# A change to a kernel

A Trainium2 kernel in raw Bass. Each change is traced through the code before it is run; then its result is given, and at the end why.

## The inputs

The reference program's inputs, by name, type and shape:

~~~text
x: float32 [2, 1024, 256]
ctx_768: float32 [2, 64, 192]
L0_xattn_Wq: float32 [256, 256]
L0_xattn_bq: float32 [256]
L0_xattn_Wk: float32 [192, 256]
L0_xattn_bk: float32 [256]
L0_xattn_Wv: float32 [192, 256]
L0_xattn_bv: float32 [256]
L0_xattn_W1: float32 [256, 512]
L0_xattn_b1: float32 [512]
L0_xattn_W2: float32 [512, 256]
L0_xattn_b2: float32 [256]
L0_ffn_wi: float32 [1024, 256]
L0_ffn_bi: float32 [1024]
L0_ffn_wo: float32 [256, 1024]
L0_ffn_bo: float32 [256]
L0_ffn_lora_A: float32 [8, 16, 256]
L0_ffn_lora_B: float32 [8, 1024, 16]
L0_ffn_gate_w: float32 [8, 256]
L0_ffn_gate_b: float32 [8]
L1_xattn_Wq: float32 [256, 256]
L1_xattn_bq: float32 [256]
L1_xattn_Wk: float32 [192, 256]
L1_xattn_bk: float32 [256]
L1_xattn_Wv: float32 [192, 256]
L1_xattn_bv: float32 [256]
L1_ffn_weight: float32 [256, 256]
L1_ffn_disha: float32 [64, 256]
~~~

## The kernel

This version passes the check below. Parts that the changes do not touch are left out, as marked.

~~~python
import numpy as np
import concourse.bass as bass
import concourse.mybir as mybir
F32 = mybir.dt.float32
F32R = mybir.dt.float32r
U32 = mybir.dt.uint32
ALU = mybir.AluOpType
ACT = mybir.ActivationFunctionType
AX = mybir.AxisListType
P = 128
BATCH, SEQ, D = 2, 1024, 256
KEYS, DC = 64, 192
# ... lines 13 to 21 left out
KC = D // P
PAIRS = HEADS // 2
PW = 2 * HD
GPC = P // PW
MXW = 2 * HEADS
CK = DC // 2
NF1 = F1 // P
NFF = DFF // P
# ... lines 30 to 32 left out
SCALE = float(HD) ** -0.5
DPAIRS = PAIRS // 2
NDF = NFF // 2
NDH = NF1 // 2
# ... lines 37 to 49 left out
VROWS = [("vmask", D), ("bvrow0", D), ("ones_pair", PW), ("heads", KC * P)]
PASSING = [("bvrow1", D), ("wq1t", KC * D)]
BQ, B1, BI, BK0, BK1, BQ1 = 0, 2, 6, 14, 16, 18
def build(nc, io):
    sb = lambda name, shape, dt=F32: nc.alloc_sbuf_tensor(name, [shape[0], int(np.prod(shape[1:]))], dt)
# ... lines 55 to 86 left out
    XTF = pair("xtf", KC, KC * T)
# ... lines 88 to 115 left out
    v0 = sb("v0", [P, BATCH * D])
# ... lines 117 to 134 left out
    XINS, XMID, XG = (r3(xin, NT), r3(xin1, NT)), r3(xmid, NT), r3(xg, NT)
    x_of_block = lambda b: XINS[b == 1]
    XN = {j: r3(t, NT) for j, t in ((1, xn1), (2, xn2))}
    XTA = pair("xta", KC, KC * T)
    XT, Q32 = r3(xn1, KC), r3(qs, KC)
    SCALES = scales[:, :].rearrange("p (n t) -> p t n", t=NT)
    QU = pair("qu", KC, KC * T)
    OA = pair("oa", KC, KC * T)
# ... lines 143 to 146 left out
    HS, HS32 = (r3(hs_h, NF1), r3(hs_l, NF1)), r3(hs32, NF1)
    stack = sb("stack", [SROWS, PAIRS * T], F32R)
    QS = r3(stack, PAIRS, rows=SROWS)
    mx = sb("mx", [P, NT * MXW])
# ... lines 151 to 154 left out
    REC, O32 = r3(rec, KC), r3(o32, KC)
# ... lines 156 to 173 left out
    kv0 = temp("kv0", [CK, 2 * D + 2 * BATCH * 2 * KEYS])
    kv1 = temp("kv1", [CK, 2 * 2 * D])
    vrows = temp("vrows", [P, sum(n for _, n in VROWS)])
    vmask, bvrow0, ones_pair, heads32 = (views(vrows, VROWS)[n] for n, _ in VROWS)
# ... lines 178 to 182 left out
    kd_h, kd_l = temp("kd_h", [P, BATCH * KC * P], F32R), temp("kd_l", [P, BATCH * KC * P], F32R)
# ... lines 184 to 188 left out
    psT, psI, psS, psP = (nc.alloc_psum_tensor(n, [P, 1024], F32) for n in ("psT", "psI", "psS", "psP"))
    T_, I_, S_, P_ = (lambda k, t=t: t[:, 512 * k:512 * k + 512] for t in (psT, psI, psS, psP))
    FIRST_BANKS = (S_(0), S_(1), T_(0), T_(1))
    BANKS = (I_(0), I_(1), S_(0), S_(1))
    TURN, SCORES, ETS = (T_(0), S_(0)), (T_(1), S_(1)), (ET, ET_END)
    as32 = lambda ap: ap.bitcast(F32)
    x_v = io["x"].rearrange("(b p t) d -> b p t d", p=P, t=NT)
    out_v = io["out"].rearrange("(b p t) d -> b p t d", p=P, t=NT)
    S = sem
    block = nc.Block()
    with block:
        @block.sync
        def _(sp):
            def load_x(b):
                if b == 2:
                    sp.wait_ge(S("ln1_xh"), NT)
                    sp.wait_ge(S("xres"), 1)
                elif b > 2:
                    if b <= TURNED:
                        sp.wait_ge(S("ln1_xh"), b * NT)
                    else:
                        sp.wait_ge(S("ln1_st"), b * NT)
                    sp.wait_ge(S("xres"), b)
                sp.dma_start(x_of_block(b), x_v[b]).then_inc(S("x_in"), 16)
            def load_xt(b):
                if b == TURNED:
                    sp.wait_ge(S("ln1_T"), b)
                else:
                    sp.wait_ge(S("ln1_l"), b)
                sp.dma_start(xn1[:, :], io["xt"][b * P:(b + 1) * P, :]).then_inc(S("xt_in"), 16)
            def across(b):
                n = b - TURNED
                sp.wait_ge(S("ln1_rs"), b + 1)
                if n > 0:
                    sp.wait_ge(S("q32"), n * KC)
                sp.dma_start(dr_scales.rearrange("(p t) -> p t", p=P), lnst[1][4][:, :]).then_inc(S("scales_out"), 16)
                sp.wait_ge(S("scales_out"), (n + 1) * 16)
                sp.dma_start(scales[:, :], dr_scales.unsqueeze(0).broadcast_to([P, T])).then_inc(S("scales_in"), 16)
            def stack_q(b, r, groups=range(GPC)):
                half = (0, 1, 0)[r]
                sp.wait_ge(S("ql" if half else "qh"), (b + 1) * KC)
                for g in groups:
                    dst = stack[PW * r:PW * r + PW, :].rearrange("p (m g n) -> p m g n", m=KC, g=GPC)[:, :, g, :]
                    sp.dma_start(as32(dst), as32(QU[half][PW * g:PW * g + PW, :, :])).then_inc(S(f"qstack{r}"), 16)
            def keys_out(hl, b):
                sp.wait_ge(S("kd_h" if hl == 0 else "kd_l"), KC)
                at = slice(b * KC * P, (b + 1) * KC * P)
                sp.dma_start(dr_kd[hl][b], as32((kd_h, kd_l)[hl][:, at])).then_inc(S(f"kd_out{hl}"), 16)
            def keys_in(hl, r, b):
                dst = as32(ks[PW * r:PW * r + PW, b * KV_S:(b + 1) * KV_S])
                sp.dma_start(dst.rearrange("p (m g n) -> p m g n", g=GPC, n=P),
                             dr_kd[hl][b].rearrange("(g p) (m n) -> p m g n", g=GPC, n=P)).then_inc(S(f"ks{b}"), 16)
            def load(n):
# ... lines 242 to 252 stand in the diff
            load("wo")
            load("lb")
            sp.dma_start(late[:, :], io["late"]).then_inc(S("ld_late"), 16)
            sp.dma_start(passing[:, :], io["passing"]).then_inc(S("ld_passing"), 16)
            sp.dma_start(GWR[:, :, KEYS:KEYS + D], io["wc"].rearrange("p (c n) -> p c n", c=KC)).then_inc(S("ld_wc"), 16)
            for b in range(BATCH):
                keys_out(0, b)
                keys_out(1, b)
            sp.wait_ge(S("kd_out0"), 32)
            sp.wait_ge(S("kd_out1"), 32)
# ... lines 263 to 275 left out
            sp.wait_ge(S("x4"), NBLK + 1)
            sp.dma_start(out_v[NBLK - 1][:, 1, :], X4[:, 1, :]).then_inc(S("stored"), 16)
            sp.wait_ge(S("stored"), 16 * (NBLK + 1))
        @block.tensor
        def _(pe):
# ... lines 281 to 289 left out
            def passes(parts, chunks, pairs, start, stop):
                for a, b in pairs:
                    for i, (out, lhs, rhs) in enumerate(parts):
                        for k, c in enumerate(chunks):
                            last = mm(out, lhs(a, c), rhs(b, c), start=start and (a, b) == pairs[0] and i == 0 and k == 0,
                                      stop=stop and k == len(chunks) - 1, skip_group_check=True)
# ... lines 296 to 300 left out
            def transposes(j, b, bank):
                for t in range(NT):
                    pe.wait_ge(S(f"ln{j}_xh"), b * NT + t + 1)
                    for c in range(KC):
                        last = nc.tensor.transpose(bank[:, c * T + t * P:c * T + (t + 1) * P],
                                                   XN[j][:, t, c * P:(c + 1) * P], ident)
                last.then_inc(S(f"ln{j}_T"), 1)
            def split_in(j, b):
                pe.wait_ge(S(f"ln{j}_l"), b + 1)
            def a_queries(b, bank=P_(0)):
                if b == 0:
                    pe.wait_ge(S("lo_w"), 1)
                elif b == 1:
                    pe.wait_ge(S("mx"), NT)
                else:
                    pe.wait_ge(S("o32"), (b - 1) * KC + 1)
                if b == TURNED:
                    pe.wait_ge(S("centred"), 6)
                parts = [(bank[:, m * T:(m + 1) * T], w("wq", m * P), x_of(XTA)) for m in range(KC)]
                pe.wait_ge(S("ln1_h"), b + 1)
                passes(parts, range(KC), ((0, 0), (1, 0)), True, False)
                pe.wait_ge(S("ln1_l"), b + 1)
                passes(parts, range(KC), ((0, 1),), False, True).then_inc(S("q_ps"), 1)
            def a_row_scores(b, t, bank=S_):
                if t == 0:
                    pe.wait_ge(S("qh"), (b + 1) * KC)
                    if b == 0:
                        pe.wait_ge(S("kb0"), 1)
                    if b == BPB:
                        pe.wait_ge(S("tables"), 4)
                    if b == 1:
# ... lines 332 to 338 stand in the diff
                last.then_inc(S("row_sc"), 1)
            def a_max_transposes(b):
                pe.wait_ge(S("mx"), (b + 1) * NT)
                pe.wait_ge(S("x1"), b)
                nc.tensor.transpose(P_(1)[0:NT * MXW, 0:P], mx[:, :], ident).then_inc(S("mxT_ps"), 1)
            def first_max_transposes():
                pe.wait_ge(S("mx"), NT)
                pe.wait_ge(S("consts"), 2)
                for t in range(NT):
                    for g in range(GPC):
# ... lines 349 to 364 stand in the diff
                for m in range(KC):
                    for g in range(GPC):
                        rows = slice(PW * g, PW * g + PW)
                        last = mm(FIRST_BANKS[g][:, m * T:(m + 1) * T], heads[rows, m * P:(m + 1) * P],
                                  mxs[rows, :], start=False, stop=True, skip_group_check=True)
                last.then_inc(S("sc"), DPAIRS)
            def a_scores(b, d):
# ... lines 372 to 380 left out
                for k in range(2):
                    last = mm(S_(d % 2)[:, k * T:(k + 1) * T], KS[:, b // BPB * PAIRS + 2 * d + k, :],
                              QS[:, 2 * d + k, :], start=True, stop=True)
                last.then_inc(S("sc"), 1)
            def first_attend(m):
                if m == 0:
                    pe.wait_ge(S("v0_ready"), 2)
                for d in (2 * m, 2 * m + 1):
                    pe.wait_ge(S("ex"), d + 1)
                    for c in (2 * d, 2 * d + 1):
                        rows = slice(PW * (c % GPC), PW * (c % GPC) + PW)
                        mm(P_(m)[rows, 0:T], v0z[:, c * PW:(c + 1) * PW], EX[:, c, :], start=True, stop=True)
                        last = mm(P_(m)[rows, T:2 * T], ones_pair, EX[:, c, :], start=True, stop=True)
                last.then_inc(S("pv"), 1)
            def a_attend(b):
# ... lines 396 to 398 left out
                for c in range(PAIRS):
# ... lines 400 to 402 left out
                    for odd in range(2):
                        keys = slice(odd * KEYS, (odd + 1) * KEYS)
                        last = mm(P_(odd)[PW * g:PW * g + PW, m * T:(m + 1) * T], v0[keys, at + c * PW:at + (c + 1) * PW],
                                  EX[keys, c, :], start=True, stop=True)
                last.then_inc(S("pv"), 1)
            def a_hidden(b, u):
                if u == 0:
                    if b == 0:
                        pe.wait_ge(S("lo_w"), 2)
                    pe.wait_ge(S("oh"), (b + 1) * KC)
                parts = [(S_(u)[:, k * T:(k + 1) * T], w("w1", (2 * u + k) * P), x_of(OA)) for k in range(2)]
                passes(parts, range(KC), ((0, 0), (1, 0)), True, False)
                if u == 0:
                    pe.wait_ge(S("ol"), (b + 1) * KC)
                passes(parts, range(KC), ((0, 1),), False, True).then_inc(S("hs_ps"), 1)
            def a_out(b, half):
                if b == 0 and half == 0:
                    pe.wait_ge(S("lo_wp"), 1)
                parts = [(P_(1)[:, t * D:(t + 1) * D], x_of(HS, t * P, P), w("w2", 0, D)) for t in range(NT)]
                pe.wait_ge(S("hsh"), b * NDH + half + 1)
# ... lines 423 to 425 left out
                pe.wait_ge(S("hsl"), (b + 1) * NDH)
                passes(parts, range(NF1), ((1, 0),), False, True).then_inc(S("x1_ps"), 1)
            def f_gate(b, h):
                if b == 0:
                    pe.wait_ge(S("lo_w"), 4)
                if h is not None:
                    pe.wait_ge(S("ql"), (h + 1) * KC)
# ... lines 433 to 497 left out
            def c_scores(b, t):
# ... lines 499 to 502 left out
                three(T_(t)[:, 0:SY], x_of(XTC, t * P, P), folded_weights(b), range(KC)).then_inc(S("sc1_ps"), 1)
            def c_transpose(b):
                pe.wait_ge(S("y"), (b + 1) * NT)
                pe.wait_ge(S("ex1"), b + 1)
                nc.tensor.transpose(T_(1)[:, 0:P], sc1[:, :], ident).then_inc(S("ex1T"), 1)
            def c_attend(b):
# ... lines 509 to 512 left out
                for t in range(NT):
                    rows = slice(t * KEYS, (t + 1) * KEYS)
# ... lines 515 to 554 left out
            def values(out, w_at, b):
                for k in range(2):
                    o = CTXD + k * 2 * P + b * P
                    last = mm(out, kv0[:, o:o + P], w_at[:, k * D:(k + 1) * D], start=k == 0, stop=k == 1)
                return last
# ... lines 560 to 566 left out
            def constant_row():
                pe.wait_ge(S("crow"), 1)
                mm(S_(0)[:, 0:D], avg[:, 1:2].broadcast_to([P, P]), am[:, 0:D], start=True, stop=True).then_inc(
                    S("crow_ps"), 1)
            def keys1():
                pe.wait_ge(S("ld_kv1"), 16)
                for m in range(KC):
                    for k in range(2):
                        last = mm(I_(0)[:, m * P:(m + 1) * P], kv1[:, WK1 + k * D + m * P:WK1 + k * D + (m + 1) * P],
                                  a1[:, CTX + k * P:CTX + (k + 1) * P], start=k == 0, stop=k == 1)
                last.then_inc(S("kt1_ps"), 1)
            def values1():
                pe.wait_ge(S("ld_kv1"), 16)
                pe.wait_ge(S("ql"), 2 * KC)
# ... lines 581 to 600 left out
            def last_f_out(b):
                def high(t, u):
                    pe.wait_ge(S("hidh"), b * NDF + u + 1)
                    for c in range(2):
                        for f in (2 * u, 2 * u + 1):
                            mm(P_(t)[:, 0:D], HH[:, f, t * P:(t + 1) * P], (WH, WL)[c]["wo"][:, f, :],
                               start=c == 0 and f == 0, stop=False, skip_group_check=True)
                def low(t, chunks=range(NFF)):
                    for f in chunks:
                        if f % 2 == 0:
                            pe.wait_ge(S("hidl"), b * NDF + f // 2 + 1)
                        last = mm(P_(t)[:, 0:D], HL[:, f, t * P:(t + 1) * P], WH["wo"][:, f, :], start=False,
                                  stop=f == NFF - 1, skip_group_check=True)
                    if f == NFF - 1:
                        last.then_inc(S("x2_ps"), 1)
# ... lines 616 to 629 left out
            def filler(bank, count):
                for _ in range(count):
                    mm(bank[:, 0:T], zeros[:, 0:P], zeros[:, :], start=True, stop=True)
# ... lines 633 to 665 left out
            def body(a, f, c, h):
# ... lines 667 to 698 left out
                if C_ and H_:
                    a_queries(h)
                if f == 0:
                    pe.wait_ge(S("gw"), 1)
                    transposes(1, h, T_(1))
# ... lines 704 to 708 left out
                if H_ and not C_:
                    a_queries(h)
# ... lines 711 to 714 left out
                if H_:
                    a_row_scores(h, 0)
                if A_:
                    a_out(a, 1)
                if F_:
                    f_out(f, 0, low=False)
                if H_:
                    a_row_scores(h, 1)
                if F_:
                    f_out(f, 1, low=False)
# ... lines 725 to 728 left out
                if A_:
                    transposes(2, a, T_(1))
                if F_:
                    f_out(f, 0, high=False)
                    f_out(f, 1, high=False)
# ... lines 734 to 736 left out
                        if f == 0:
                            pe.wait_ge(S("vv_l"), 2)
                        c_turn(f)
                    f_base(a, 0)
                    f_base(a, 1)
                elif F_:
                    c_turn(f)
            def opening():
# ... lines 745 to 778 stand in the diff
                constant_parts()
                pe.wait_ge(S("kt1"), 1)
                values(I_(0)[:, 0:D], kv0, 1).then_inc(S("v0_ps"), 1)
                transposes(2, 0, T_(1))
                constant_row()
                folded_keys()
# ... lines 785 to 790 stand in the diff
            opening()
            for i in range(1, NBLK):
                body(i, i - 1, i - 2 if i >= 2 else None, i + 1 if i + 1 < NBLK else None)
            drain(NBLK - 1, NBLK - 2)
            end(NBLK - 1)
        @block.scalar
        def _(act):
            A = nc.scalar.activation
            def first_maxima():
                act.wait_ge(S("mxT_ps"), 1)
                A(mxs[:, :], P_(1)[:, 0:T], ACT.Identity).then_inc(S("mstack"), NT)
            def first_exps(m):
                act.wait_ge(S("sc"), DPAIRS)
                for g in range(GPC):
                    last = A(EX[:, m * GPC + g, :], FIRST_BANKS[g][:, m * T:(m + 1) * T], ACT.Exp, scale=SCALE)
                    if g % 2:
                        last.then_inc(S("ex"), 1)
            def normalise(j, b, src):
                act.wait_ge(S(f"ln{j}_nmr"), b + 1)
                for t in range(NT):
                    A(XN[j][:, t, :], src[:, t, :], ACT.Identity, scale=lnst[j][4][:, t:t + 1],
                      bias=lnst[j][5][:, t:t + 1]).then_inc(S(f"ln{j}_xh"), 1)
            def high(j, b, dst, bank):
                act.wait_ge(S(f"ln{j}_T"), b + 1)
                A(dst[0], bank.rearrange("p (c n) -> p c n", c=KC), ACT.Identity).then_inc(S(f"ln{j}_h"), 1)
            def across_high(b):
                act.wait_ge(S("xt_in"), (b - TURNED + 1) * 16)
                act.wait_ge(S("q_ps"), b)
                A(XTA[0], XT, ACT.Identity).then_inc(S("ln1_h"), 1)
# ... lines 820 to 823 left out
            def queries(b):
                for m in range(KC):
                    if b < TURNED:
                        act.wait_ge(S("q_ps"), b + 1)
                        src = (I_(1) if b == 1 else P_(0))[:, m * T:(m + 1) * T]
                    else:
                        act.wait_ge(S("q32"), (b - TURNED) * KC + m + 1)
                        src = Q32[:, m, :]
                    A(QU[0][:, m, :], src, ACT.Identity, bias=cols[:, BQ + m:BQ + m + 1]).then_inc(S("qh"), 1)
            def maxima(b):
                act.wait_ge(S("mxT_ps"), b + 1)
                for t in range(NT):
                    A(QS[3 * PW:SROWS, :, t * P:(t + 1) * P],
                      P_(1)[t * MXW:t * MXW + HEADS, 0:P].unsqueeze(1).broadcast_to([HEADS, PAIRS, P]),
                      ACT.Identity).then_inc(S("mstack"), 1)
            def exps(b, d):
                act.wait_ge(S("sc"), b * DPAIRS + d + 1)
                A(EX[:, 2 * d:2 * d + 2, :], S_(d % 2).rearrange("p (k n) -> p k n", k=2), ACT.Exp,
                  scale=SCALE).then_inc(S("ex"), 1)
            def odd_heads(b):
                act.wait_ge(S("pv"), b + KC)
                act.wait_ge(S("ol"), b * KC)
                A(o32[:, :], P_(1), ACT.Identity).then_inc(S("num_odd"), 1)
            def attended(b, m):
                act.wait_ge(S("o32"), b * KC + m + 1)
                A(OA[0][:, m, :], O32[:, m, :], ACT.Identity).then_inc(S("oh"), 1)
            def hidden(b, u):
                act.wait_ge(S("hs_ps"), b * NDH + u + 1)
                for k in range(2):
                    c = 2 * u + k
                    last = A(HS32[:, c, :], S_(u)[:, k * T:(k + 1) * T], ACT.Relu, bias=cols[:, B1 + c:B1 + c + 1])
                last.then_inc(S("hs"), 1)
            def hidden_high(b, u):
                act.wait_ge(S("hs"), b * NDH + u + 1)
                A(HS[0][:, 2 * u:2 * u + 2, :], HS32[:, 2 * u:2 * u + 2, :], ACT.Identity).then_inc(S("hsh"), 1)
# ... lines 859 to 861 left out
            def lora_high(b):
                act.wait_ge(S("amT"), b + 1)
                A(AT[0], P_(0).rearrange("p (c n) -> p c n", c=2), ACT.Identity).then_inc(S("ath"), 1)
# ... lines 865 to 879 left out
            def linear(b):
                if b > 0:
                    act.wait_ge(S("x4"), b)
                for t in range(NT):
                    act.wait_ge(S("sc1_ps"), b * NT + t + 1)
                    A(YS[:, t, :], T_(t)[:, 0:SY], ACT.Identity).then_inc(S("y"), 1)
            def weights_high(b):
                act.wait_ge(S("ex1T"), b + 1)
                A(ET[0][:, 0, :], T_(1)[:, 0:P], ACT.Identity).then_inc(S("eh"), 1)
# ... lines 889 to 891 left out
            def load(n):
                act.dma_start(raw[n][:, :], io[n]).then_inc(S("ld_" + n), 16)
            def stack_q(half, r, g):
                dst = stack[PW * r:PW * r + PW, :].rearrange("p (m g n) -> p m g n", m=KC, g=GPC)[:, :, g, :]
                act.dma_start(as32(dst), as32(QU[half][PW * g:PW * g + PW, :, :])).then_inc(S(f"qstack{r}"), 16)
# ... lines 897 to 914 left out
            def end(b):
# ... lines 916 to 936 left out
                A(XN[2][:, 0, :], P_(0)[:, D:2 * D], ACT.Identity, scale=rec1[:, 0:1]).then_inc(S("zs"), 1)
                act.wait_ge(S("x4"), b + 1)
                act.dma_start(out_v[b][:, 0, :], X4[:, 0, :]).then_inc(S("stored"), 16)
            def body(a, f, c, h):
# ... lines 941 to 947 left out
                if f == 0:
                    act.wait_ge(S("v1t_ps"), 1)
                    A(v1t[:, :], T_(0), ACT.Identity).then_inc(S("v1t"), 1)
                    act.wait_ge(S("v1"), 1)
                    A(VV[0][:, 0:2 * BATCH:2, :], r3(v1, BATCH), ACT.Identity).then_inc(S("vv_h"), 1)
                if F_:
# ... lines 954 to 962 left out
                    if H_ and h < TURNED:
                        normalise(1, h, x_of_block(h))
                    elif H_:
# ... lines 966 to 979 left out
                if f == 0:
                    high(1, h, XTA, T_(1))
                if C_ and H_:
                    queries(h)
# ... lines 984 to 989 left out
                if H_ and not C_:
                    queries(h)
                if A_ and not C_:
                    hidden_high(a, 1)
                if f == 0:
                    act.wait_ge(S("vw_ps"), 1)
                    A(VV[0][:, 1:2 * BATCH:2, :], T_(0).rearrange("p (b n) -> p b n", b=BATCH), ACT.Identity).then_inc(
# ... lines 997 to 1002 left out
                if A_:
                    normalise(2, a, XMID)
                    high(2, a, XTF, T_(1))
                if H_:
                    maxima(h)
                if F_:
                    high(3, f, XTC, T_(0))
# ... lines 1010 to 1013 left out
            act.dma_start(a1[:, :], io["a1"]).then_inc(S("ld_a1"), 16)
            load("wq")
            load("w1")
            load("w2")
            def opening():
                high_weights("wq")
                act.wait_ge(S("kt0_ps"), 1)
                act.wait_ge(S("ld_first"), 16)
                for m in range(KC):
                    A(kt0_h[:, m * P:(m + 1) * P], I_(0)[:, m * P:(m + 1) * P], ACT.Identity,
                      bias=cols[:, BK0 + m:BK0 + m + 1]).then_inc(S("kt0_h"), 1)
                normalise(1, 0, x_of_block(0))
# ... lines 1026 to 1039 stand in the diff
                hidden(0, 0)
# ... lines 1041 to 1046 stand in the diff
                normalise(2, 0, XMID)
                high(2, 0, XTF, T_(1))
                act.wait_ge(S("g_ps"), 1)
                for b in range(BATCH):
                    A(GWR[:, :, b * (KEYS + D):b * (KEYS + D) + KEYS],
                      T_(0)[:, 0:KC * P].rearrange("p (c b k) -> p c b k", c=KC, b=BATCH)[:, :, b, :],
                      ACT.Identity).then_inc(S("g_in"), 1)
                A(gb[:, :], T_(0)[:, 256:256 + P], ACT.Identity).then_inc(S("gb"), 1)
# ... lines 1055 to 1063 left out
        def _(dve):
            V = nc.vector
            SUB, ADD, MULT, MAX = ALU.subtract, ALU.add, ALU.mult, ALU.max
# ... lines 1067 to 1082 left out
            def low(j, b, dst, bank):
                dve.wait_ge(S(f"ln{j}_h"), b + 1)
                V.tensor_tensor(dst[1], bank.rearrange("p (c n) -> p c n", c=KC), as32(dst[0]), SUB).then_inc(
                    S(f"ln{j}_l"), 1)
            def queries_scaled(b):
# ... lines 1088 to 1090 left out
                for m in range(KC):
                    V.tensor_tensor(Q32[:, m, :].rearrange("p (t n) -> p t n", t=NT),
                                    P_(0)[:, m * T:(m + 1) * T].rearrange("p (t n) -> p t n", t=NT), SCALES,
                                    MULT).then_inc(S("q32"), 1)
            def centred_low():
                dve.wait_ge(S("centred"), 5)
                V.tensor_tensor(wl["wq"][:, :], qs[:, :], as32(wh["wq"][:, :]), SUB).then_inc(S("centred"), 1)
            def queries_low(b):
                dve.wait_ge(S("qh"), (b + 1) * KC)
                for m in range(KC):
                    V.scalar_tensor_tensor(out=QU[1][:, m, :],
                                           in0=((I_(1) if b == 1 else P_(0))[:, m * T:(m + 1) * T] if b < TURNED
                                                else Q32[:, m, :]),
                                           scalar=cols[:, BQ + m:BQ + m + 1], in1=as32(QU[0][:, m, :]),
                                           op0=ADD, op1=SUB).then_inc(S("ql"), 1)
            def row_max(b, t, ps=psS):
                dve.wait_ge(S("row_sc"), b * NT + t + 1)
                V.reduce_max(MX[:, t, :], ps[:, :].rearrange("p (h k) -> p h k", h=HEADS), AX.X).then_inc(S("mx"), 1)
            def first_attended(m):
                dve.wait_ge(S("pv"), m + 1)
                V.reciprocal(REC[:, m, :], P_(m)[:, T:2 * T]).then_inc(S("rec"), 1)
                dve.wait_ge(S("rec"), m + 1)
                V.tensor_tensor(O32[:, m, :], P_(m)[:, 0:T], REC[:, m, :], MULT).then_inc(S("o32"), 1)
            def denominators(b):
                dve.wait_ge(S("pv"), b + KC)
                V.tensor_copy(den, P_(0)[:, T:2 * T]).then_inc(S("rec"), 1)
                for n, (bank, m) in enumerate(((0, 0), (1, 0), (1, 1))):
# ... lines 1118 to 1120 left out
                    V.copy_predicated(den, lanes[:, n:n + 1].bitcast(U32).broadcast_to([P, T]),
                                      P_(bank)[:, m * T:(m + 1) * T]).then_inc(S("rec"), 1)
# ... lines 1123 to 1125 left out
            def numerators(b):
                V.copy_predicated(o32[:, :], lanes[:, 3:4].bitcast(U32).broadcast_to([P, KC * T]), P_(0)).then_inc(
                    S("rec"), 1)
            def attended(b, m):
# ... lines 1130 to 1134 left out
                V.tensor_tensor(O32[:, m, :], O32[:, m, :], REC[:, m, :], MULT).then_inc(S("o32"), 1)
            def first_residual(b):
# ... lines 1137 to 1140 left out
                V.tensor_tensor(xmid[:, :], P_(1), xr[:, :], ADD).then_inc(S("x1"), 1)
            def experts(b):
# ... lines 1143 to 1152 left out
                V.tensor_tensor(r3(srtd, NT), srt3, srt3[:, :, 0:1].broadcast_to([P, NT, EXPERTS]), SUB).then_inc(
# ... lines 1154 to 1165 left out
                V.tensor_tensor(am[:, T:2 * T], am[:, 2 * T:3 * T], am[:, 0:T], SUB).then_inc(S("am"), 1)
# ... lines 1167 to 1175 left out
            def lora_low(b):
                dve.wait_ge(S("ath"), b + 1)
                V.tensor_tensor(AT[1], P_(0).rearrange("p (c n) -> p c n", c=2), as32(AT[0]), SUB).then_inc(S("atl"), 1)
# ... lines 1179 to 1207 left out
            def weights_low(b):
                dve.wait_ge(S("eh"), b + 1)
                V.tensor_tensor(ET[1][:, 0, :], T_(1)[:, 0:P], as32(ET[0][:, 0, :]), SUB).then_inc(S("el"), 1)
# ... lines 1211 to 1248 left out
            def tile_low(j, b, t, dst):
                dve.wait_ge(S(f"ln{j}_h"), b + t + 1)
                part = slice(t * P, (t + 1) * P)
                V.tensor_tensor(dst[1][:, :, part], TURN[t][:, 0:KC * P].rearrange("p (c n) -> p c n", c=KC),
                                as32(dst[0][:, :, part]), SUB).then_inc(S(f"ln{j}_l"), 1)
            def end(b):
# ... lines 1255 to 1277 left out
                for t in range(NT):
# ... lines 1279 to 1283 left out
                    V.tensor_tensor(ETS[t][1][0:KEYS, 0, :], TURN[t][0:KEYS, 0:P], as32(ETS[t][0][0:KEYS, 0, :]),
                                    SUB).then_inc(S("el"), 1)
# ... lines 1286 to 1302 left out
            def body(a, f, c, h):
# ... lines 1304 to 1311 left out
                if f == 0:
                    dve.wait_ge(S("gw_mean"), 1)
                    V.tensor_tensor(GWR, GWR, T_(1)[:, 0:GW].unsqueeze(1).broadcast_to([P, KC, GW]), SUB).then_inc(
# ... lines 1315 to 1334 left out
                if f == 0:
                    dve.wait_ge(S("vv_h"), 1)
                    V.tensor_tensor(VV[1][:, 0:2 * BATCH:2, :], r3(v1, BATCH), as32(VV[0][:, 0:2 * BATCH:2, :]),
                                    SUB).then_inc(S("vv_l"), 1)
# ... lines 1339 to 1341 left out
                if H_ and h < TURNED:
                    low(1, h, XTA, T_(1))
                if f == 0:
                    dve.wait_ge(S("gw_h"), 1)
                    V.tensor_tensor(gw_l[:, :], gw[:, :], as32(gw_h[:, :]), SUB).then_inc(S("gw_l"), 1)
                if F_:
                    hidden_sum(f, 3)
                if H_:
                    queries_low(h)
                if H_:
                    row_max(h, 0)
# ... lines 1353 to 1356 left out
                if H_:
                    row_max(h, 1)
# ... lines 1359 to 1362 left out
                if A_:
                    low(2, a, XTF, T_(1))
                if f == 0:
                    dve.wait_ge(S("vv_h"), 2)
                    V.tensor_tensor(VV[1][:, 1:2 * BATCH:2, :], T_(0).rearrange("p (b n) -> p b n", b=BATCH),
                                    as32(VV[0][:, 1:2 * BATCH:2, :]), SUB).then_inc(S("vv_l"), 1)
# ... lines 1369 to 1374 left out
                if F_:
                    low(3, f, XTC, T_(0))
# ... lines 1377 to 1379 left out
            def low_weights(n, k=0, parts=1):
                dve.wait_ge(S("hi_w"), HIGH_ORDER.index(n) + 1)
                at = slice(k * WIDTHS[n] // parts, (k + 1) * WIDTHS[n] // parts)
                V.tensor_tensor(wl[n][:, at], raw[n][:, at], as32(wh[n][:, at]), SUB).then_inc(S("lo_w"), 1)
            def diagonal(kd, kt, signal):
                for m in range(KC):
                    V.tensor_tensor(
                        kd[:, :].rearrange("p (b m h k) -> p b m h k", b=BATCH, m=KC, h=2)[:, :, m],
                        as32(kt[:, m * P:(m + 1) * P]).rearrange("p (b k) -> p b k", b=BATCH).unsqueeze(2).broadcast_to(
                            [P, BATCH, 2, KEYS]),
                        pmask.unsqueeze(1).unsqueeze(3).broadcast_to([P, BATCH, 2, KEYS]), MULT).then_inc(S(signal), 1)
            def first_values(b, bank):
                dve.wait_ge(S("v0_ps"), b + 1)
                at = slice(b * D, (b + 1) * D)
                V.tensor_tensor(v0[:, at], bank[:, 0:D], vmask, MULT).then_inc(S("v0"), 1)
                dve.wait_ge(S("v0"), b + 1)
                V.tensor_tensor(v0[:, at], v0[:, at], bvrow0, ADD).then_inc(S("v0_ready"), 1)
# ... lines 1397 to 1402 stand in the diff
                                cols[:, BK1:BK1 + KC].unsqueeze(2).broadcast_to([P, KC, P]), ADD).then_inc(S("kt1"), 1)
            def values_of_second():
                dve.wait_ge(S("ld_passing"), 16)
                dve.wait_ge(S("v1_ps"), 1)
                V.tensor_tensor(r3(v1, BATCH), I_(1).rearrange("p (b n) -> p b n", b=BATCH),
                                bvrow1.unsqueeze(1).broadcast_to([P, BATCH, D]), ADD).then_inc(S("v1"), 1)
            def constant():
                dve.wait_ge(S("ld_late"), 16)
                dve.wait_ge(S("crow_ps"), 2)
                V.scalar_tensor_tensor(out=crow[:, :], in0=late[:, 0:D], scalar=2.0, in1=S_(0)[:, 0:D],
                                       op0=MULT, op1=ADD).then_inc(S("crow"), 1)
            V.memset(avg[:, 0:1], 1.0 / D)
            V.memset(avg[:, 1:2], 1.0 / PW).then_inc(S("consts"), 1)
            V.memset(mx[:, :], 0.0).then_inc(S("consts"), 1)
            V.memset(zeros[:, :], 0.0).then_inc(S("consts"), 1)
            V.memset(mhalf[:, :], -0.5).then_inc(S("consts"), 1)
            def opening():
                dve.wait_ge(S("x_in"), 16)
                norm_stats(1, 0, x_of_block(0))
                low_weights("wq")
                dve.wait_ge(S("kt0_h"), KC)
                for m in range(KC):
                    V.scalar_tensor_tensor(out=kt0_l[:, m * P:(m + 1) * P], in0=I_(0)[:, m * P:(m + 1) * P],
                                           scalar=cols[:, BK0 + m:BK0 + m + 1], in1=as32(kt0_h[:, m * P:(m + 1) * P]),
                                           op0=ADD, op1=SUB).then_inc(S("kt0_l"), 1)
                diagonal(kd_h, kt0_h, "kd_h")
                V.tensor_tensor(r3(kb, BATCH * KC)[:, 0:KC, :].rearrange("p m (h k) -> p m h k", h=8),
                                as32(kt0_h[:, :]).rearrange("p (m b k) -> p m b k", m=KC, b=BATCH)[:, :, 0].unsqueeze(
                                    2).broadcast_to([P, KC, 8, KEYS]),
                                kmask.unsqueeze(1).unsqueeze(3).broadcast_to([P, KC, 8, KEYS]), MULT).then_inc(S("kb0"), 1)
# ... lines 1433 to 1466 stand in the diff
                experts(0)
                gates(0)
                dve.wait_ge(S("nbi"), 1)
            opening()
            for i in range(1, NBLK):
                body(i, i - 1, i - 2 if i >= 2 else None, i + 1 if i + 1 < NBLK else None)
            drain(NBLK - 1, NBLK - 2)
            end(NBLK - 1)
        @block.gpsimd
        def _(pool):
            G_ = nc.gpsimd
            def scale(j, b):
                _, _, ve, nm, rs, nmr = lnst[j]
                pool.wait_ge(S(f"ln{j}_ve"), (b + 1) * (2 if j < 3 else 1))
                if j == 1 and b > TURNED:
                    pool.wait_ge(S("scales_out"), (b - TURNED) * 16)
                G_.tensor_tensor(rs[:, :], ve[:, :], mhalf[:, :], ALU.pow).then_inc(S(f"ln{j}_rs"), 1)
                if j > 2 or j == 1 and b >= TURNED:
                    return
                pool.wait_ge(S(f"ln{j}_rs"), b + 1)
                G_.tensor_tensor(nmr[:, :], nm[:, :], rs[:, :], ALU.mult).then_inc(S(f"ln{j}_nmr"), 1)
            def attended_low(b, m):
                pool.wait_ge(S("oh"), b * KC + m + 1)
                G_.tensor_tensor(OA[1][:, m, :], O32[:, m, :], as32(OA[0][:, m, :]), ALU.subtract).then_inc(S("ol"), 1)
            def across_low(h):
                pool.wait_ge(S("ln1_h"), h + 1)
                G_.tensor_tensor(XTA[1], XT, as32(XTA[0]), ALU.subtract).then_inc(S("ln1_l"), 1)
            def hidden_low(b, u):
                pool.wait_ge(S("hsh"), b * NDH + u + 1)
                two = slice(2 * u, 2 * u + 2)
                G_.tensor_tensor(HS[1][:, two, :], HS32[:, two, :], as32(HS[0][:, two, :]), ALU.subtract).then_inc(
                    S("hsl"), 1)
            def sum_low(b, u):
                pool.wait_ge(S("hidh"), b * NDF + u + 1)
                two = slice(2 * u, 2 * u + 2)
                G_.tensor_tensor(HL[:, two, :], R1[:, two, :], as32(HH[:, two, :]), ALU.subtract).then_inc(
# ... lines 1503 to 1510 left out
            def residual(b):
# ... lines 1512 to 1514 left out
                G_.tensor_tensor(r3(xr, NT), x_of_block(b), b2row.unsqueeze(1).broadcast_to([P, NT, D]), ALU.add).then_inc(
                    S("xres"), 1)
            def query_sums():
                pool.wait_ge(S("lo_w"), 1)
                pool.wait_ge(S("centred"), 2)
                G_.tensor_tensor(qs[:, :], as32(wh["wq"][:, :]), as32(wl["wq"][:, :]), ALU.add).then_inc(S("centred"), 1)
# ... lines 1521 to 1524 left out
            def drain(f, c):
# ... lines 1526 to 1528 left out
                scale(4, c)
# ... lines 1530 to 1549 left out
            def body(a, f, c, h):
                A_, F_, C_, H_ = (v is not None for v in (a, f, c, h))
                if H_:
                    scale(1, h)
# ... lines 1554 to 1561 left out
                if A_:
                    attended_low(a, 0)
                    attended_low(a, 1)
                if f == 0:
                    low_weights("wo", 1, 2)
                if a == TURNED - 2:
                    query_sums()
                if A_:
                    hidden_low(a, 0)
                    hidden_low(a, 1)
                if a == TURNED - 2:
                    query_weights()
                if C_:
                    scale(4, c)
# ... lines 1576 to 1578 left out
                if A_:
                    scale(2, a)
                if H_:
                    residual(h)
                if F_:
                    scale(3, f)
            def low_weights(n, k, parts):
                pool.wait_ge(S("hi_w"), HIGH_ORDER.index(n) + 1)
                at = slice(k * WIDTHS[n] // parts, (k + 1) * WIDTHS[n] // parts)
                G_.tensor_tensor(wl[n][:, at], raw[n][:, at], as32(wh[n][:, at]), ALU.subtract).then_inc(S("lo_wp"), 1)
# ... lines 1589 to 1594 left out
            def second_row_keys():
                for m in range(KC):
                    last = G_.tensor_tensor(
                        KB[:, KC + m, :].rearrange("p (h k) -> p h k", h=8),
                        as32(kt0_h[:, m * P + KEYS:(m + 1) * P]).unsqueeze(1).broadcast_to([P, 8, KEYS]),
                        kmask.unsqueeze(2).broadcast_to([P, 8, KEYS]), ALU.mult)
                last.then_inc(S("tables"), 1)
            def opening():
                pool.wait_ge(S("consts"), 4)
# ... lines 1604 to 1620 stand in the diff
                low_weights("lb", 0, 1)
                pool.wait_ge(S("kt0_h"), KC)
                second_row_keys()
                pool.wait_ge(S("crow_ps"), 1)
                low_weights("wo", 0, 2)
            opening()
            for i in range(1, NBLK):
                body(i, i - 1, i - 2 if i >= 2 else None, i + 1 if i + 1 < NBLK else None)
            drain(NBLK - 1, NBLK - 2)
            end(NBLK - 1)
IN = ["x", "xt", "a1", "first", "kept", "wq", "kv0", "vrows", "kv1", "passing", "w1", "w2", "ga", "lb", "late", "wi", "wo",
      "wc"]
def kernel(x, ctx_768, **w):
    import concourse.bacc as bacc
    from concourse.bass_utils import run_bass_kernel_spmd
    def rows(a):
# ... lines 1637 to 1646 left out
    small = {
# ... lines 1648 to 1662 left out
        "wq1t": rows(np.asarray(w["L1_xattn_Wq"]).T),
# ... lines 1664 to 1666 left out
    arrays = {
# ... lines 1668 to 1670 left out
        "kv0": side([crows(w["L0_xattn_Wv"]), np.concatenate([ct, ct], axis=3).reshape(CK, -1)]),
        "kv1": side([crows(w["L1_xattn_Wk"]), crows(w["L1_xattn_Wv"])]),
        "vrows": side([small[n] for n, _ in VROWS]),
# ... lines 1674 to 1677 left out
        "wq": rows(w["L0_xattn_Wq"]), "w1": rows(w["L0_xattn_W1"]), "w2": rows(w["L0_xattn_W2"]),
        "ga": rows(np.concatenate([np.asarray(w["L0_ffn_lora_A"]).reshape(EXPERTS * RANK, D),
                                   np.asarray(w["L0_ffn_gate_w"])], axis=0).T),
        "lb": np.asarray(w["L0_ffn_lora_B"]).transpose(0, 2, 1).reshape(EXPERTS * RANK, DFF),
        "wi": rows(np.asarray(w["L0_ffn_wi"]).T), "wo": rows(np.asarray(w["L0_ffn_wo"]).T),
        "wc": rows(np.asarray(w["L1_ffn_weight"]).T),
    }
    nc = bacc.Bacc("TRN2", target_bir_lowering=False, num_devices=1)
    io, feeds = {}, {}
    for n in IN:
        feeds[f"in_{n}"] = np.ascontiguousarray(arrays[n])
        io[n] = nc.dram_tensor(f"in_{n}", feeds[f"in_{n}"].shape, F32, kind="ExternalInput").ap()
    io["out"] = nc.dram_tensor("out", (BATCH * SEQ, D), F32, kind="ExternalOutput").ap()
# ... lines 1691 to 1693 left out
~~~

## The check

Each version is built for the chip and then run in the instruction-level simulator with its race detector on. The run must end, and the outputs must be finite and agree with the reference within bounds. A version can fail by a data race, a semaphore race, a deadlock, NaN or inf, wrong values, a read of memory that it has not written, or a refusal by the build. The simulator fills memory that was never written with NaN and refuses most reads of bytes that still belong to an earlier tile.

## Change 1, to the kernel above

~~~diff
--- before.py
+++ after.py
@@ -242,11 +242,11 @@
                 sp.dma_start(raw[n][:, :], io[n]).then_inc(S("ld_" + n), 16)
             load_x(0)
             sp.dma_start(first[:, :], io["first"]).then_inc(S("ld_first"), 16)
+            sp.dma_start(kv0[:, :], io["kv0"]).then_inc(S("ld_kv0"), 16)
+            sp.dma_start(vrows[:, :], io["vrows"]).then_inc(S("ld_vrows"), 16)
             sp.dma_start(kept[:, :], io["kept"]).then_inc(S("ld_kept"), 16)
-            sp.dma_start(kv0[:, :], io["kv0"]).then_inc(S("ld_kv0"), 16)
             sp.wait_ge(S("x_in"), 16)
             load_x(1)
-            sp.dma_start(vrows[:, :], io["vrows"]).then_inc(S("ld_vrows"), 16)
             load("wi")
             load("ga")
             sp.dma_start(kv1[:, :], io["kv1"]).then_inc(S("ld_kv1"), 16)
@@ -332,7 +332,9 @@
                         pe.wait_ge(S("ex"), DPAIRS)
                     if b > 1:
                         pe.wait_ge(S("hs"), b * NDH)
-                elif b > 0:
+                elif b == 1:
+                    pe.wait_ge(S("hs"), NDH)
+                elif b > 1:
                     pe.wait_ge(S("mx"), b * NT + t)
                 for m in range(KC):
                     last = mm(bank(m), QU[0][:, m, t * P:(t + 1) * P], KB[:, b // BPB * KC + m, :], start=True, stop=True)
@@ -349,16 +351,19 @@
                         last = mm(P_(1)[PW * g:PW * g + PW, t * P:(t + 1) * P], mx[:, t * MXW:(t + 1) * MXW], ident,
                                   start=True, stop=True)
                 last.then_inc(S("mxT_ps"), 1)
-            def first_scores():
-                pe.wait_ge(S("mx"), 1)
-                pe.wait_ge(S("ql"), KC)
-                pe.wait_ge(S("kd_l"), KC)
-                for m in range(KC):
-                    for x, y in ((0, 0), (1, 0), (0, 1)):
+            def first_scores(pairs):
+                for x, y in pairs:
+                    for m in range(KC):
+                        if (x, y) == (0, 0):
+                            pe.wait_ge(S("mx"), 1)
+                        elif x:
+                            pe.wait_ge(S("kd_l"), KC)
+                        else:
+                            pe.wait_ge(S("ql"), m + 1)
                         for g in range(GPC):
                             rows = slice(PW * g, PW * g + PW)
                             mm(FIRST_BANKS[g][:, m * T:(m + 1) * T], (kd_h, kd_l)[x][rows, m * P:(m + 1) * P],
-                               QU[y][rows, m, :], start=m == 0 and x == 0 and y == 0, stop=False, skip_group_check=True)
+                               QU[y][rows, m, :], start=m == 0 and (x, y) == (0, 0), stop=False, skip_group_check=True)
             def first_scores_less_maxima():
                 pe.wait_ge(S("tables"), 1)
                 pe.wait_ge(S("mstack"), NT)
@@ -745,34 +750,33 @@
                 pe.wait_ge(S("consts"), 3)
                 filler(P_(1), 4)
                 keys0()
-                filler(P_(1), 3)
+                pe.wait_ge(S("ld_kv0"), 16)
+                values(S_(0)[:, 0:D], kv0, 0).then_inc(S("v0_ps"), 1)
                 pe.wait_ge(S("ld_first"), 16)
                 transposes(1, 0, T_(1))
                 filler(P_(1), 2)
                 a_queries(0)
-                filler(P_(1), 2)
+                filler(P_(1), 1)
+                pe.wait_ge(S("v0"), 1)
                 a_row_scores(0, 0)
                 pe.wait_ge(S("kt0_l"), KC)
                 a_row_scores(0, 1, I_)
-                pe.wait_ge(S("ql"), KC)
-                transposes(1, 1, P_(0))
-                first_scores()
+                first_scores(((0, 0), (1, 0)))
                 first_max_transposes()
-                pe.wait_ge(S("ld_kv0"), 16)
-                values(I_(0)[:, 0:D], kv0, 0).then_inc(S("v0_ps"), 1)
+                first_scores(((0, 1),))
                 first_scores_less_maxima()
-                a_queries(1, I_(1))
                 first_attend(0)
                 first_attend(1)
-                a_row_scores(1, 0, T_)
-                pe.wait_ge(S("v0"), 1)
-                keys1()
                 query_means()
+                transposes(1, 1, I_(0))
                 a_hidden(0, 0)
                 pe.wait_ge(S("centred"), 2)
                 a_hidden(0, 1)
-                a_row_scores(1, 1, T_)
+                a_queries(1, I_(1))
+                keys1()
                 a_out(0, 0)
+                a_row_scores(1, 0, T_)
+                a_row_scores(1, 1, S_)
                 a_out(0, 1)
                 values1()
                 a_max_transposes(1)
@@ -785,6 +789,7 @@
                 f_gate(0, 1)
                 pe.wait_ge(S("v1"), 1)
                 pe.wait_ge(S("gb"), 1)
+                pe.wait_ge(S("v0"), BATCH)
                 fold_turn()
                 f_base(0, 0)
                 f_base(0, 1)
@@ -1026,14 +1031,13 @@
                 high(1, 0, XTA, T_(1))
                 high_weights("w1")
                 queries(0)
-                normalise(1, 1, x_of_block(1))
-                high(1, 1, XTA, P_(0))
                 high_weights("w2")
                 first_maxima()
                 first_exps(0)
                 first_exps(1)
-                queries(1)
+                normalise(1, 1, x_of_block(1))
                 attended(0, 0)
+                high(1, 1, XTA, I_(0))
                 high_weights("wi")
                 attended(0, 1)
                 high_weights("ga")
@@ -1041,6 +1045,7 @@
                 hidden_high(0, 0)
                 hidden(0, 1)
                 hidden_high(0, 1)
+                queries(1)
                 high_weights("lb")
                 act.wait_ge(S("crow_ps"), 1)
                 A(am[:, 0:D], S_(0)[:, 0:D], ACT.Identity).then_inc(S("crow"), 1)
@@ -1397,6 +1402,13 @@
                 if b == 0:
                     dve.wait_ge(S("v0_ready"), 1)
                     V.tensor_tensor(v0z[:, :], v0[:, at], vmask, MULT).then_inc(S("v0_ready"), 1)
+            def attended_low(b, m):
+                dve.wait_ge(S("oh"), b * KC + m + 1)
+                V.tensor_tensor(OA[1][:, m, :], O32[:, m, :], as32(OA[0][:, m, :]), SUB).then_inc(S("ol"), 1)
+            def hidden_low(b, u):
+                dve.wait_ge(S("hsh"), b * NDH + u + 1)
+                two = slice(2 * u, 2 * u + 2)
+                V.tensor_tensor(HS[1][:, two, :], HS32[:, two, :], as32(HS[0][:, two, :]), SUB).then_inc(S("hsl"), 1)
             def keys_of_second():
                 dve.wait_ge(S("kt1_ps"), 1)
                 V.tensor_tensor(r3(kt1, KC), I_(0)[:, 0:KC * P].rearrange("p (m n) -> p m n", m=KC),
@@ -1433,34 +1445,36 @@
                 low(1, 0, XTA, T_(1))
                 dve.wait_ge(S("kt0_l"), KC)
                 diagonal(kd_l, kt0_l, "kd_l")
+                dve.wait_ge(S("ld_vrows"), 16)
+                first_values(0, S_(0)[:, 0:D])
+                row_max(0, 0)
+                row_max(0, 1, psI)
+                queries_low(0)
+                low_weights("w1")
                 dve.wait_ge(S("x_in"), 32)
                 dve.wait_ge(S("ln1_xh"), NT)
                 norm_stats(1, 1, x_of_block(1))
-                queries_low(0)
-                row_max(0, 0)
-                row_max(0, 1, psI)
-                low(1, 1, XTA, P_(0))
-                dve.wait_ge(S("ld_vrows"), 16)
-                first_values(0, I_(0)[:, 0:D])
-                low_weights("w1")
                 V.tensor_scalar(nbi[:, :], cols[:, BI:BI + NFF], -1.0, None, MULT).then_inc(S("nbi"), 1)
                 first_attended(0)
                 first_attended(1)
+                attended_low(0, 1)
                 dve.wait_ge(S("centred"), 1)
                 V.tensor_copy(wqm[:, :], S_(1)[:, 0:D]).then_inc(S("centred"), 1)
+                low(1, 1, XTA, I_(0))
+                low_weights("wi", 1, 2)
+                keys_of_second()
+                hidden_low(0, 1)
                 queries_low(1)
-                row_max(1, 0, psT)
-                keys_of_second()
-                low_weights("ga")
-                row_max(1, 1, psT)
-                low_weights("wi", 1, 2)
                 first_residual(0)
                 dve.wait_ge(S("x1"), 1)
                 norm_stats(2, 0, XMID)
+                row_max(1, 0, psT)
+                row_max(1, 1)
+                low_weights("ga")
                 values_of_second()
+                low(2, 0, XTF, T_(1))
+                constant()
                 first_values(1, I_(0)[:, 0:D])
-                constant()
-                low(2, 0, XTF, T_(1))
                 dve.wait_ge(S("ld_wc"), 16)
                 V.tensor_tensor(GWR[:, :, KEYS:KEYS + D], GWR[:, :, KEYS:KEYS + D],
                                 late[:, D:2 * D].unsqueeze(1).broadcast_to([P, KC, D]), ADD).then_inc(S("wc_sum"), 1)
@@ -1604,17 +1618,15 @@
                 scale(1, 0)
                 pool.wait_ge(S("ld_kept"), 16)
                 residual(0)
-                scale(1, 1)
                 pool.wait_ge(S("ld_vrows"), 16)
                 G_.tensor_copy(heads[:, :], heads32).then_inc(S("tables"), 1)
                 pool.wait_ge(S("ld_first"), 16)
                 indicators(0)
                 indicators(1)
                 low_weights("w2", 0, 1)
+                scale(1, 1)
                 attended_low(0, 0)
-                attended_low(0, 1)
                 hidden_low(0, 0)
-                hidden_low(0, 1)
                 low_weights("wi", 0, 2)
                 scale(2, 0)
                 residual(1)
~~~

### Trace

1. Hunks, in order.
 - SP: `kv0` and `vrows` DMAs move ahead of `kept` and `load_x(1)`.
 - `a_row_scores`: for t=1, b=1 waits `hs`≥NDH instead of `mx`.
 - `first_scores(pairs)`: split by (x, y), with the waits `mx`, `kd_l`, `ql` spread over the pairs.
 - PE opening: `values(...,0)` goes to S_(0); a `v0` wait is added; block 1's transposes go to I_(0); `a_queries(1)`, `keys1` and both row scores move later, with t=1 scores in S_.
 - PE: new `v0`≥BATCH wait before `fold_turn`.
 - ACT: block 1's `normalise`, `high` and `queries` move later.
 - DVE: new `attended_low` and `hidden_low`, and a reordered opening.
 - Pool: `scale(1, 1)` moves after w2; (0,1) of `attended_low` and `hidden_low` are gone.

2. Sizes. `row_max` splits 1024 columns into HEADS×64, so HEADS=16, HD=16, PW=32, GPC=4, PAIRS=8, DPAIRS=4, KC=2. NT=2, T=256, and NF1=4 from B1=2 and BI=6, so NDH=2.

3. DMAs. `x_in` still gets 16, then SP waits, then 16 more. Each of `ld_kv0` and `ld_vrows` has one increment of 16. Readers wait: PE has `ld_kv0`, DVE and Pool have `ld_vrows`. PE's `ones_pair` and `v0z` follow `v0_ready`≥2, which DVE raises after `ld_vrows`. Closed.

4. Is S_(0) safe for the early values? PE writes S_(0)[:, 0:256] and raises `v0_ps` to 1. DVE `first_values(0)` reads it in the multiply that raises `v0`; the later add and `v0z` touch SBUF only. PE then has `pe.wait_ge(S("v0"), 1)` before `a_row_scores(0, 0)` fills S_. Cycle? DVE reaches `first_values(0)` after `low(1,0)` and `kd_l`, needing `ln1_h` and `kt0_l`, which depend on PE work issued before the wait. Closed.

5. Row scores 0. t=1 goes to I_, after `kt0_l`≥2, so DVE (and before it ACT) has left I_(0). For b=0, t=1, neither new arm is taken. `row_max(0,0)` and `(0,1,psI)` need `row_sc` 1 and 2, both issued with no later DVE dependency.

6. `first_scores` accumulation. Order is (0,0): m=0 g=0..3, m=1; then (1,0); later (0,1). The start flag is on m=0 of (0,0), once per bank, since bank g belongs to group g. The Trainium skill's PSUM page says start clears the bank's bits, so m=1's first write overwrites and everything later adds. The split by `first_max_transposes` writes P_(1) only. Four row groups hit four different banks, so the row-tile collision does not arise.

7. Waits of that split. (0,0): `mx`≥1 frees S_, and T_(1) was freed by `ln1_l`≥1 in `a_queries(0)`. Is `kd_h` ready without a named wait? `diagonal(kd_h, ...)` precedes `row_max(0,0)` on DVE, whose queue the skill calls strict FIFO, with the whole `kd_l` and v0 work between; the v0 multiply's semaphore was also met on PE. (1,0) waits `kd_l`≥2. (0,1) waits `ql`≥1, then 2. Closed. `queries_low(0)` after the maxima has no wait that PE's `mx` consumers could block.

8. P banks. `first_max_transposes` writes P_(1) after fillers only. `first_attend(0)` writes P_(0): ACT's read precedes `qh`, DVE's read gave `ql`≥2, waited in (0,1). `first_attend(1)` writes P_(1) after `mstack`≥2. `EX` counts: two increments per m, total 4, matching d+1 up to 4.

9. `transposes(1, 1, I_(0))`. Previous reader of I_(0) is `row_max(0,1,psI)`; `first_max_transposes` waited `mx`≥2. `xn1` is rewritten by `normalise(1,1)` after ACT saw `ln1_T`≥1 in `high(1,0)`. It needs `ln1_nmr`≥2 from Pool `scale(1,1)`, now behind w2, which needs `hi_w` 3. ACT does w2 before `normalise(1,1)`, so there is no cycle. Statistics reuse is guarded by `ln1_xh`≥2 on DVE.

10. XTA reuse. `high(1,1)` follows `queries(0)`, which waited `q_ps`≥1; DVE `low(1,1)` follows `ln1_h`≥2. Closed.

11. Cycle around attended. ACT: `attended(0,0)`, `high(1,1)`, wi, `attended(0,1)`. DVE: `first_attended`, `attended_low(0,1)` (needs `oh` 2), wqm copy, `low(1,1)`. ACT `high(1,1)` needs PE `transposes(1,1)`, which comes after `query_means` and before `a_hidden`; nothing printed there needs DVE's `attended_low`. The body of `query_means` is left out. PE's `a_hidden(0,0)` then needs `ol` 2, from Pool (0,0) and DVE (0,1). The chain runs forward.

12. Two engines raising `ol` and `hsl`: can a wait be met by the wrong pair? Printed waits are `ol`≥(b+1)·KC or b·KC, and `hsl`≥(b+1)·NDH: 2 requires both block-0 increments. The third `ol` needs `oh` 3, which needs block 1's attention, after PE consumed 2. The third `hsl` needs `hsh` 3 likewise. The SBUF operands are legal on DVE, and `O32`/`HS32` are ready by `oh`/`hsh`. Lines 423–425 of `a_out` are left out. Closed on what is printed.

13. Hidden and queries 1. S_(1) holds wqm until `centred`≥2, waited before `a_hidden(0,1)`; S_(0) was freed by the `ex` waits. `a_queries(1, I_(1))`: `mx`≥2 frees I_(1). It also waits `ln1_h`≥2 and `ln1_l`≥2, which free I_(0) for `keys1`. DVE reaches `keys_of_second` after wi, needing only ACT's wi. QU is overwritten by `queries(1)` after ACT passed `sc`, so PE's block-0 reads are over.

14. Row scores 1. t=0 in T_: `ex`≥4 frees it. t=1 in S_: `hs`≥2 covers both hidden reads. ACT order is hidden, then `queries(1)`; `qh`≥4 follows. Neither row score waits for block 1's `row_max`, so PE reaches `a_out(0,1)`, needing `hsl` 2. DVE has `hidden_low(0,1)` before `first_residual`. Then `row_max(1,0,psT)` and `row_max(1,1)` read psT and psS respectively, matching the banks. `a_max_transposes(1)` waits `mx`≥4 and `x1`≥1, freeing S_, T_ and P_(1) for constants, transposes and itself.

15. Weight counts. DVE now does wq, w1, wi, ga; the printed low-weight waits are 1, 2 and 4, so exchanging third and fourth is harmless. ACT makes wi before ga.

16. Tail. DVE: `values_of_second`, `low(2,0)`, `constant`, `first_values(1)`. PE: `values1`, constants, kt1 wait, values 1 into I_(0), `transposes(2,0)`, `constant_row`. `low(2,0)` needs the transposes; `constant` needs `crow_ps` 2; `first_values(1)` needs `v0_ps` 2, all earlier on PE. `low(2,0)` no longer implies I_(0) was read. `f_gate(0, 1)` lies between; its `ql` wait for h suggests P_(0), but its bank lines are left out. `fold_turn` is covered by `v0`≥2.

17. Overlays. `vrows` is a `temp`, and its last read now follows `low(2,0)`'s write of XTF. The placement is left out, so no conflict can be shown.

18. Forecast. Every printed bank handover and count closes. The riskiest new access is I_(0)/S_ reuse in the opening, closed by `ln1_l`≥2, `hs`≥NDH and the added `v0` wait. A race on hidden bank or overlay lines remains the main residual risk. The change is expected to pass.

Verdict before the run: it passes the check (chance of passing: 80 in 100).

### Result

The version passed the check.

## Why change 1 passed

A near version failed with a data race:

~~~text
PsumBankConflict: PSUM bank conflict (core 0): PE WRITE(psI) and the earlier DVE READ(psI) both use PSUM bank 2, partitions 0-31, and nothing orders them: the earlier instruction is DVE instruction #61 and engine PE is only synchronized with DVE instructions through #60.
Prior Instruction I-3799 : DVE TensorTensor wait:S[v0_ps]>=2 out=[dt.float32@v0_set+256:[[512, 128], [1, 256]]] in=[dt.float32@psI_set:[[1024, 128], [1, 256]], dt.float32@vrows_63_set:[[800, 128], [1, 256]]] op=AluOpType.mult  update:S[v0]++1
[cut]
~~~

From that version to this one:

~~~diff
--- before.py
+++ after.py
@@ -790,4 +790,5 @@
                 pe.wait_ge(S("v1"), 1)
                 pe.wait_ge(S("gb"), 1)
+                pe.wait_ge(S("v0"), BATCH)
                 fold_turn()
                 f_base(0, 0)
~~~

The weakest place is I_(0) late in the opening. PE runs `values(I_(0)[:, 0:D], kv0, 1)`, and DVE reads the result in `first_values(1, I_(0)[:, 0:D])`, whose multiply raises `v0` to 2.

In the near version, PE wrote `psI` again with nothing ordering it after that read. The message names the reader: `wait:S[v0_ps]>=2`, `psI_set`, `update:S[v0]++1`, DVE #61. PE was synchronized only through #60. The PE instruction is cut off; its place in `f_base(0, 0)` is likely, since the added line before that call cured the race.

In the printed DVE order `constant()`, a single instruction, directly precedes `first_values(1, ...)`, so #60 is likely `constant`. In the kernel before the change, `first_values(1, ...)` came before `constant()` and `low(2, 0, XTF, T_(1))`, so a PE wait on either also covered the read. Which wait that was is left out.

`pe.wait_ge(S("v0"), BATCH)` waits for 2. Only the two multiplies raise `v0`, one per batch, so 2 means the second has finished reading. No cycle forms: PE has already issued the values, transposes and constant row that DVE needs.

The rule comes from the message: accesses by two engines to one bank and partition group must be ordered. The Trainium skill's PSUM page agrees.

On a chip. No chip run of this version is shown, and a pass in the simulator leaves that open.

The trace in hindsight. The forecast was right. Step 16 decided it: "`low(2,0)` no longer implies I_(0) was read", answered by "`fold_turn` is covered by `v0`≥2". Step 18's sentence on the riskiest access names the added `v0` wait, but alongside `ln1_l` and `hs`, without singling it out.

The recounts hold: `ex` reaches 4, `hs` 2, `ol` 2 for block 0, `v0` 2.

Steps 11, 12, 16 and 17 rested on left-out lines: `query_means`, part of `a_out`, the banks of `f_gate` and `fold_turn`, and the overlay of `vrows`. Step 9's `hi_w` 3 assumes the left-out `HIGH_ORDER`. The pass settles those doubts for the simulator only; the near message shows that a PE write to `psI` did need the wait.

To carry over. When a reader of a PSUM bank moves later in its engine's queue, past an instruction whose semaphore used to cover it, check that the bank's next writer still waits on something that covers the reader, such as the reader's own increment.
